# A change to a kernel

A Trainium2 kernel in raw Bass. Each change is traced through the code before it is run; then its result is given, and at the end why.

## The inputs

From the reference program:

~~~python
kernel_name = 'mk_seq_preln_d1_jaxref_r4_531247'
_drawn_inputs = setup_inputs
def setup_inputs(seed: int=0):
    np.random.seed(seed)
    _w = jnp.asarray
    def _L0_attn_setup():
        import jax, jax.numpy as jnp
        import numpy as np
        D_MODEL = 256
        NHEAD = 16
        HEAD_DIM = D_MODEL // NHEAD
        key = jax.random.key(seed)
        ks = jax.random.split(key, 5)
        s = 1.0 / np.sqrt(D_MODEL)
        x = jax.random.normal(ks[0], (4, 512, D_MODEL), dtype=jnp.float32)
        W_qkv = jax.random.uniform(ks[1], (D_MODEL, 3 * D_MODEL), jnp.float32, -s, s)
        b_qkv = jax.random.uniform(ks[2], (3 * D_MODEL,), jnp.float32, -s, s)
        W_out = jax.random.uniform(ks[3], (D_MODEL, D_MODEL), jnp.float32, -s, s)
        b_out = jax.random.uniform(ks[4], (D_MODEL,), jnp.float32, -s, s)
        return {'x': x, 'W_qkv': W_qkv, 'b_qkv': b_qkv, 'W_out': W_out, 'b_out': b_out}
    _L0_attn_in = _L0_attn_setup()
    def _L0_ffn_setup():
        import jax, jax.numpy as jnp
        import numpy as np
        B, L, D, H, E, TOP_K = (4, 512, 256, 1024, 8, 2)
        LN_EPS = 1e-05
        key = jax.random.key(seed)
        ks = jax.random.split(key, 8)
        x = jax.random.normal(ks[0], (B, L, D), dtype=jnp.float32)
        gate_w = jax.random.normal(ks[1], (D, E), dtype=jnp.float32) / np.sqrt(D)
        w1 = jax.random.normal(ks[2], (E, D, H), dtype=jnp.float32) / np.sqrt(D)
        b1 = jnp.zeros((E, H), dtype=jnp.float32)
        w2 = jax.random.normal(ks[3], (E, H, D), dtype=jnp.float32) / np.sqrt(H)
        b2 = jnp.zeros((E, D), dtype=jnp.float32)
        gamma = jnp.ones((D,), dtype=jnp.float32)
        beta = jnp.zeros((D,), dtype=jnp.float32)
        return {'x': x, 'gate_w': gate_w, 'w1': w1, 'b1': b1, 'w2': w2, 'b2': b2, 'gamma': gamma, 'beta': beta}
    _L0_ffn_in = _L0_ffn_setup()
    _d = {'L0_attn_x': _L0_attn_in['x'], 'L0_attn_W_qkv': _L0_attn_in['W_qkv'], 'L0_attn_b_qkv': _L0_attn_in['b_qkv'], 'L0_attn_W_out': _L0_attn_in['W_out'], 'L0_attn_b_out': _L0_attn_in['b_out'], 'L0_ffn_gate_w': _L0_ffn_in['gate_w'], 'L0_ffn_w1': _L0_ffn_in['w1'], 'L0_ffn_b1': _L0_ffn_in['b1'], 'L0_ffn_w2': _L0_ffn_in['w2'], 'L0_ffn_b2': _L0_ffn_in['b2'], 'L0_ffn_gamma': _L0_ffn_in['gamma'], 'L0_ffn_beta': _L0_ffn_in['beta']}
    _x0 = _d['L0_attn_x']
    _d['L0_attn_x'] = jax.random.normal(jax.random.fold_in(jax.random.key(seed), 1), (8, 512, 256), dtype=_x0.dtype)
    del _x0
    return _d
def setup_inputs(seed=0):
    import zlib
    import numpy as np
    out = dict(_drawn_inputs(seed))
    spreads = {'L0_ffn_b1': (0.0, 0.314),
     'L0_ffn_b2': (0.0, 0.1),
     'L0_ffn_gamma': (1.0, 0.2),
     'L0_ffn_beta': (0.0, 0.1)}
    factors = {}
    for name, (base, spread) in spreads.items():
        noise = np.random.default_rng([zlib.crc32(name.encode()), seed]).standard_normal(out[name].shape)
        drawn = base * np.exp(spread * noise) if base else spread * noise
        out[name] = jnp.asarray(drawn.astype(out[name].dtype))
    for name, factor in factors.items():
        out[name] = (out[name] * factor).astype(out[name].dtype)
    return out
~~~

## The kernel

This version passes the check below. Parts that the changes do not touch are left out, as marked.

~~~python
import math
from contextlib import ExitStack
import concourse.bass as bass
import concourse.mybir as mybir
ALU = mybir.AluOpType
ACT = mybir.ActivationFunctionType
AX = mybir.AxisListType
F32 = mybir.dt.float32
F16 = mybir.dt.float16
BF16 = mybir.dt.bfloat16
I32 = mybir.dt.int32
P = 128
NEG = -1.0e30
EPS = 1e-5
class Area:
    def __init__(self, base, start, end):
        self.base, self.at, self.end = base, start, end
    def take(self, words, dt=F32, **dims):
        a, self.at = self.at, self.at + words
        assert self.at <= self.end, (self.at, self.end)
        v = self.base[:, a:a + words]
        if dt != F32:
            v = v.bitcast(dt)
        if dims:
            names = list(dims)
            v = v.rearrange(f"p ({' '.join(names)}) -> p {' '.join(names)}", **{k: dims[k] for k in names[1:]})
        return v
class Once:
    def __init__(self, engine):
        self.engine, self.past = engine, {}
    def wait_ge(self, sem, value):
        if value > self.past.get(sem, 0):
            self.past[sem] = value
            self.engine.wait_ge(sem, value)
class Steps:
    def __init__(self, sem):
        self.sem, self.count = sem, 0
    def mark(self, instruction):
        instruction.then_inc(self.sem, 1)
        self.count += 1
        return self.count
def build(nc, t):
    B, T, D = t["L0_attn_x"].shape
    E, _, F = t["L0_ffn_w1"].shape
    HD = 16
    H = D // HD
    SCALE = HD ** -0.5
    KC = D // P
# ... lines 49 to 52 left out
    HG = 4
# ... lines 54 to 60 left out
    ROW = D + E
# ... lines 62 to 88 left out
    with ctx:
        sems = {}
        def sem(name):
            if name not in sems:
                sems[name] = ctx.enter_context(nc.semaphore(name))
            return sems[name]
# ... lines 95 to 102 left out
        slots_dram = dram("slot_tokens", (E * N, 1), I32)
        tops_dram = dram("tops_of_rows", (P, 5), F32)
        late_dram = dram("late_weights", (6, P, 2, HALF), F16)
        weights = ctx.enter_context(nc.sbuf_tensor("weights", [P, E * EW], F32))
# ... lines 107 to 113 stand in the diff
        upper_b = keep.take(P // 2, BF16)
        ones_b = keep.take(P // 2, BF16)
# ... lines 116 to 122 stand in the diff
        token_of = keep.take(NT, I32)
        spare_row = keep.take(LOCAL, I32)
        running = keep.take(E)
        b1_sb = keep.take(E * FC, e=E, c=FC)
        stat = keep.take(32)
        tops = keep.take(2 * 2 * E, m=2, h=2, e=E)
        qk_stat = keep.take(24)
        tile_f = keep.take(TILES)
        tile_of = keep.take(TILES, I32)
        taken = keep.take(E)
        so_far = [keep.take(E) for _ in PARTS[:ALL + 1]]
        slot_token = keep.take(CHUNKS_TO[TILES], I32)
        column_of = keep.take(TILES, I32)
        b1_now = [keep.take(FC) for _ in range(2)]
        share = keep.take(TC * E, c=TC, e=E)
        weight = [keep.take(TC) for _ in range(2)]
        weight_u = [keep.take(TC) for _ in range(2)]
        HEAD = keep.at
# ... lines 141 to 146 left out
        a2 = Area(arena, HEAD, WORDS)
        lent = Area(weights, (E - LATE) * EW, E * EW)
# ... lines 149 to 151 left out
        PT_AT, PT_LEN = (0, 640, 1024, 512), TT * (TT + 1) // 2 * P
        p_T = [area.take(HG * PT_LEN, h=HG, c=PT_LEN) for area in (lent, a2)]
# ... lines 154 to 160 left out
        o_inverse = [a2.take(T) for _ in range(KC)]
        sums = [a2.take(HG * TT) for _ in range(2)]
        turned = a2.take(KC * T, k=KC, t=T)
        x2 = a2.take(TT * D, t=TT, d=D)
        rows = a2.take(TT * D, t=TT, d=D)
# ... lines 166 to 186 left out
        before = a2.take(TT * E, t=TT, e=E)
        by_choice = a2.take(TT * TOPK * E, t=TT, k=TOPK, e=E)
        rank, chunk, row_base, slot_at = (a2.take(TT * TOPK, dt, t=TT, k=TOPK) for dt in (F32, I32, F32, F32))
        slot_index = [a2.take(TT * TOPK, I32, t=TT, k=TOPK) for _ in range(2)]
        counts = a2.take((TT + 1) * E)
        shares = a2.take(TT * E, t=TT, e=E)
        a1 = Area(weights, MIDDLE.start * EW, MIDDLE.stop * EW)
        x_in = [a1.take(TT * D, t=TT, d=D) for _ in range(4)]
        x_norm = [a1.take(TT * D, t=TT, d=D) for _ in range(2)]
        x_T = [a1.take(KC * T, k=KC, t=T) for _ in range(2)]
# ... lines 197 to 202 stand in the diff
        moments_1 = [a1.take(2 * TT * 6, t=2 * TT, s=6) for _ in range(2)]
        mean_var_1 = [a1.take(2 * TT * 2, t=2 * TT, s=2) for _ in range(2)]
        newton_1 = [[a1.take(2 * TT) for _ in range(4)] for _ in range(2)]
        a3 = Area(arena, W_AT, W_END)
        y = [a3.take(TC * D, c=TC, d=D) for _ in range(2)]
        left, tiles_int = a3.take(E), a3.take(E, I32)
        tiles_e, ends, starts, ones_e, newly, column_e, column_2, further, table_at = (a3.take(E) for _ in range(9))
        column_f = a3.take(max(n for _, n, _, _ in PARTS))
        chunks_int, odd = a3.take(E, I32), a3.take(E)
        ended = a3.take(max(n for _, n, _, _ in PARTS) * E, j=max(n for _, n, _, _ in PARTS), e=E)
        table = a3.take(2 * E * LOCAL, I32, e=E, c=2 * LOCAL)
        a4 = Area(arena, HEAD, STACKS_END)
# ... lines 215 to 219 left out
        a5 = Area(arena, STACKS_END, STACKS_END + HG * PT_LEN)
        h_high = a5.take(FC * TILE // 2, F16, c=FC, s=TILE)
        h_low = a5.take(FC * TILE // 2, F16, c=FC, s=TILE)
        b2_all = a5.take(E * D)
        weighed_b2 = [a5.take(TC * D, c=TC, d=D) for _ in range(2)]
# ... lines 225 to 250 left out
        def at(tick, stage, n):
            table_of.setdefault(tick, []).append((stage, n))
# ... lines 253 to 294 left out
        for i, base in enumerate(split_ticks):
# ... lines 296 to 302 left out
        for i in late_order:
            at(UNITS * UNIT - 4, "load_late", i)
        at(UNITS * UNIT + 3, "gelu_table", 0)
        ranked_at = {}
# ... lines 307 to 318 stand in the diff
            for step in range(13):
                at(base + 220 + 2 * step, "rsqrt", (b, step))
            at(base + 246, "shifts", b)
            for tt in range(TT):
# ... lines 323 to 331 left out
            at(base + 372, "gate", b)
# ... lines 333 to 384 left out
        TAKEN_BY = {"top_turn": "top_copy", "out_proj": "copy_out", "turn_x": "copy_x", "gate": "copy_gate",
                    "count": "copy_count"}
        uses, side, freed = [], {}, {"act_freed": 0, "exped": 0}
        for stage, n in timetable:
# ... lines 389 to 392 left out
            elif stage in TAKEN_BY:
                freed["act_freed"] += 1
                side[(stage, n)] = (len(uses), len(side) + 1)
                uses.append(((stage, n), (TAKEN_BY[stage], n), "act_freed", freed["act_freed"]))
# ... lines 397 to 408 left out
        last_turn = {bank: max(i for i in range(LAST_TURN + 1) if bank_of[i] == bank) for bank in TURNS}
# ... lines 410 to 416 left out
        def attention_left(bank):
            if bank in last_turn:
                return sem(uses[last_turn[bank]][2]), uses[last_turn[bank]][3]
            if bank == O_BANK:
                return sem("o_copied"), UNITS
            return sem("maxed"), M_SLOTS * UNITS
        def side_bank(stage, n):
            return turn_bank(side[(stage, n)][0])
        def side_out(stage, n):
            number = side[(stage, n)][0]
            return sem(uses[number][2]), uses[number][3]
        def side_made(stage, n):
            return side[(stage, n)][1]
# ... lines 430 to 444 left out
        def over_tiles(vec):
            return vec.unsqueeze(1).broadcast_to([P, TT, vec.shape[1]])
        def column(c, n):
            return c.unsqueeze(2).broadcast_to([P, TT, n])
        def rows_of(vector):
            return vector.partition_broadcast(P)
# ... lines 451 to 454 left out
        def tensor(pe):
# ... lines 456 to 466 left out
            def project(b):
# ... lines 468 to 471 left out
                for half in range(2):
                    for s in range(2):
                        tt = half * 2 + s
                        for k in range(KC):
                            m = pe.matmul(banks[:, (4, 7)[half], s * D:(s + 1) * D],
                                          x_T[b % 2][:, k, tt * P:(tt + 1) * P], w_qkv[:, k, 2 * D:3 * D],
                                          start=(k == 0), stop=(k == KC - 1))
                    m.then_inc(sem("v_made"), 1)
                for c in range(2 * KC):
                    number = 2 * KC * b + c
                    bank = banks[:, 5 + c % 2, :]
                    if number >= 2:
                        w.wait_ge(sem("qk_full"), number - 1)
                    for k in range(KC):
                        m = pe.matmul(bank, w_qkv[:, k, c * P:(c + 1) * P], x_T[b % 2][:, k, :],
# ... lines 487 to 506 left out
            def maxima_scores(u, slot, j):
                half = slice(HALF_ROWS * j, HALF_ROWS * j + TOPS_AT)
                bank = max_banks(u, slot)[:, j, :]
                blocks = (((0, 1, 0), (1, 1, 2 * P)) if slot == 4 else ((slot // 2, 3, 0),) if slot % 2 == 0 else
                          ((slot // 2, 2, 0), (slot // 2, 0, 3 * P)))
                for h, qt, to in blocks:
                    pe.matmul(bank[:, to:to + (qt + 1) * P], q_st[u % 4][half, h, qt * P:qt * P + P],
                              k_st[u % 4][half, h, 0:(qt + 1) * P], start=(to == 0), stop=False, skip_group_check=True)
            def maxima_masks(u, slot):
                for j in range(PAIR):
                    bank = max_banks(u, slot)[:, j, :]
                    if slot == 4:
                        masked = bank.rearrange("p (h k) -> p h k", h=2)[:, :, P:2 * P]
                    elif slot % 2 == 0:
                        masked = bank[:, 3 * P:T]
                    else:
                        masked = bank[:, 2 * P:T].rearrange("p (h k) -> p h k", h=2)
# ... lines 524 to 539 left out
                m.then_inc(sem("scored_T"), 1)
# ... lines 541 to 553 left out
            def turn_tops(bank):
                return pe.transpose(bank.bitcast(F16)[0:TOPS * HG * TT, 0:P],
# ... lines 556 to 560 left out
            def top_turn(u):
                w.wait_ge(sem("top_split"), u + 1)
                bank = take_side("top_turn", u)
                turn_tops(bank).then_inc(sem("side_made"), 1)
            def weigh(u, kt):
# ... lines 566 to 573 left out
                for h in range(HG):
                    a, width = PT_AT[kt], T - kt * P
                    m = pe.matmul(banks[32 * h:32 * h + 32, O_BANK, kt * P:T], v_and_ones(u, kt, h),
                                  p_T[u % 2][:, h, a:a + width], start=(kt == W_ORDER[0]), stop=(kt == W_ORDER[-1]),
                                  tile_position=(0, 32 * h))
                m.then_inc(sem("weighed"), 1)
# ... lines 580 to 591 stand in the diff
                bank = take_side("turn_x", (b, k))
                for tt in range(TT):
                    m = pe.transpose(bank[:, tt * P:(tt + 1) * P], rows[:, tt, k * P:(k + 1) * P], ident)
                m.then_inc(sem("side_made"), 1)
            def gate(b):
                w.wait_ge(*side_out("turn_x", (b, 1)))
                bank = take_side("gate", b)
                for tt in range(TT):
                    for k in range(KC):
                        m = pe.matmul(bank[:, tt * E:(tt + 1) * E], turned[:, k, tt * P:(tt + 1) * P], gate_w[:, k, :],
                                      start=(k == 0), stop=(k == KC - 1))
                m.then_inc(sem("side_made"), 1)
            def count(b):
                w.wait_ge(sem("chosen"), b + 1)
                bank = take_side("count", b)
                for tt in range(TT + 1):
                    terms = [(ones_b, s) for s in range(tt)] + ([(upper_b, tt)] if tt < TT else [])
                    for i, (which, s) in enumerate(terms):
                        m = pe.matmul(bank[:, tt * E:(tt + 1) * E], which, chosen[:, s, :],
                                      start=(i == 0), stop=(i == len(terms) - 1))
                m.then_inc(sem("side_made"), 1)
            def turn_tokens(j):
# ... lines 614 to 618 left out
                for k in range(KC):
                    for c in range(CHUNKS[j]):
                        m = pe.transpose(banks[:, 0, k * TILE + c * P:k * TILE + (c + 1) * P],
                                         gathered[j % 3][:, c, k * P:(k + 1) * P], ident)
# ... lines 623 to 626 left out
            def hidden(j, c2):
# ... lines 628 to 644 left out
                bank = banks[:, 1 + c2, :]
                for c in range(2):
                    f = (2 * c2 + c) * P
                    terms = [(k, wp, xp) for k in range(KC) for wp, xp in ((0, xh), (0, xl), (1, xh))]
                    for i, (k, wp, xp) in enumerate(terms):
                        m = pe.matmul(bank[:, c * TILE:c * TILE + WIDTH[j]], w1[:, k, wp, f:f + P],
# ... lines 651 to 653 left out
            def expert_out(j, pair):
# ... lines 655 to 659 left out
                bank = banks[:, 6, :]
                w.wait_ge(sem("late_in1"), 16 * (LENT - LATE_FIRST))
                w.wait_ge(sem("h_low"), FC // 2 * j + pair + 1)
                for c in range(CHUNKS[j]):
                    for f in (2 * pair, 2 * pair + 1):
                        for i, (hp, wp) in enumerate(((h_high, 0), (h_high, 1), (h_low, 0))):
                            m = pe.matmul(bank[:, c * D:(c + 1) * D], hp[:, f, c * P:(c + 1) * P],
# ... lines 667 to 679 left out
            for stage, n in timetable:
# ... lines 681 to 686 left out
                elif stage == "out_proj":
                    out_proj(*n)
                elif stage == "turn_x":
                    turn_x(*n)
                elif stage == "gate":
                    gate(n)
# ... lines 693 to 700 left out
        def scalar(act):
# ... lines 702 to 722 left out
            def turn(b):
                if b >= 2:
                    w.wait_ge(sem("qk_made"), 2 * KC * (b - 1))
                for k in range(KC):
                    w.wait_ge(sem("x_turned"), 2 * b + k + 1)
                    act.copy(x_T[b % 2][:, k, :], banks[:, (4, 7)[k], :]).then_inc(sem("xT"), 1)
# ... lines 729 to 751 left out
            def copy_tops(bank):
                return act.copy(top_T[0:TOPS * HG * TT, :], bank.bitcast(F16)[0:TOPS * HG * TT, 0:P])
            def exponentials(u, i):
                for s in range(2):
                    if u >= 2:
# ... lines 757 to 762 stand in the diff
                    h, kt, _ = blocks[0]
                    if kt == 2:
                        act.activation(p_T[u % 2][:, j:HG:PAIR, 2 * T:PT_LEN], bank.rearrange("p (h c) -> p h c", h=2),
                                       ACT.Exp, scale=EXP_SCALE).then_inc(sem("exped"), 1)
                    else:
                        act.activation(p_T[u % 2][:, PAIR * h + j, PT_AT[kt]:PT_AT[kt] + T], bank, ACT.Exp,
                                       scale=EXP_SCALE).then_inc(sem("exped"), 1)
            def top_copy(u):
                w.wait_ge(sem("side_made"), side_made("top_turn", u))
                w.wait_ge(sem("top_in"), 16 * PAIR * u)
                copy_tops(side_bank("top_turn", u)).then_inc(sem("act_freed"), 1)
            def copy_o(u):
                w.wait_ge(sem("weighed"), TT * (u + 1))
                if u > 0:
# ... lines 777 to 783 stand in the diff
                w.wait_ge(sem("shifts"), b + 1)
                if b > 0:
                    w.wait_ge(sem("rows_out"), 16 * b)
                    w.wait_ge(sem("side_made"), side_made("turn_x", (b - 1, 1)))
                else:
                    w.wait_ge(sem("spare_acc"), 16)
                m = act.activation(rows[:, tt, :], x2[:, tt, :], ACT.Identity, bias=shift[:, 1, tt:tt + 1],
# ... lines 791 to 793 left out
            def scale_sum(b, tt):
                m = act.activation(x2[:, tt, :], x2[:, tt, :], ACT.Identity, bias=shift[:, 0, tt:tt + 1],
                                   scale=one_more[:, tt:tt + 1])
                if tt == TT - 1:
                    m.then_inc(sem("summed"), 1)
            def gap_exp(b):
                w.wait_ge(sem("gap"), b + 1)
# ... lines 801 to 809 stand in the diff
                    w.wait_ge(sem("chosen"), b)
                act.copy(logit, side_bank("gate", b)[:, 0:TT * E].rearrange("p (t e) -> p t e", t=TT)).then_inc(
                    sem("act_freed"), 1)
            def copy_count(b):
                w.wait_ge(sem("side_made"), side_made("count", b))
                if b > 0:
                    w.wait_ge(sem("counted"), b)
                act.copy(counts, side_bank("count", b)[:, 0:(TT + 1) * E]).then_inc(sem("act_freed"), 1)
# ... lines 818 to 833 left out
                    w.wait_ge(sem("scored_T"), BANKS_A_UNIT * UNITS)
# ... lines 835 to 847 left out
            def weigh_b2(j):
# ... lines 849 to 854 left out
                for c in range(CHUNKS[j]):
                    m = act.activation(weighed_b2[j % 2][:, c, :], b2_all[:, bass.ds(expert * D, D)], ACT.Copy,
# ... lines 857 to 912 left out
        def vector(v):
            w = Once(v)
            own = Steps(sem("vector_steps"))
            def both(out, a, b, op):
# ... lines 917 to 925 stand in the diff
                if step == 1:
                    return v.tensor_scalar(y_.bitcast(I32), y_.bitcast(I32), -1.0, float(0x5F3759DF), ALU.mult, ALU.add)
                if step % 3 == 2:
# ... lines 929 to 960 left out
            def qk_scales():
                w.wait_ge(sem("w_qkv_in"), 48)
                for i in range(2):
                    v.tensor_reduce(Q_OWN[:, i:i + 1], w_qkv[:, :, i * D:(i + 1) * D], AX.XY, ALU.max,
# ... lines 965 to 968 left out
            def qk_scales_2():
                w.wait_ge(sem("qk_all"), 1)
                exponent, up = Q_TMP[:, 0:2].bitcast(I32), Q_TMP[:, 2:4].bitcast(I32)
                m = own.mark(v.scalar_tensor_tensor(Q_OWN[:, 0:2], Q_ALL[:, 0:2], float(D), Q_ALL[:, 2:4], ALU.mult,
                                                    ALU.add))
                w.wait_ge(own.sem, m)
                m = own.mark(v.tensor_scalar(exponent, Q_OWN[:, 0:2].bitcast(I32), 23, None, ALU.logical_shift_right))
# ... lines 976 to 981 left out
                own.mark(v.tensor_scalar(Q_SCALE.bitcast(I32), up, 23, None, ALU.logical_shift_left))
                m = own.mark(v.tensor_scalar(Q_UNDO.bitcast(I32), exponent, 23, None, ALU.logical_shift_left))
# ... lines 984 to 989 left out
            def project(b, following):
# ... lines 991 to 999 left out
                for c in range(2 * KC):
# ... lines 1001 to 1006 left out
                    both(qk_part[b % 2][c][:, 1, :], qk_full[number % 2], qk_part[b % 2][c][:, 0, :], ALU.subtract).then_inc(
# ... lines 1008 to 1015 left out
            def find_scales():
                w.wait_ge(sem("vectors_in"), 96)
# ... lines 1018 to 1022 left out
            def find_scales_2():
                w.wait_ge(sem("all_tops"), 16)
                root = math.ceil(math.sqrt(D))
# ... lines 1026 to 1031 left out
                m = own.mark(v.scalar_tensor_tensor(S_TOP[:, 3:4], S_TOP[:, 2:3], float(D), S_TOP[:, 0:1],
# ... lines 1033 to 1036 left out
                m = own.mark(v.tensor_scalar(S_TMP[:, 0:4].bitcast(I32), S_TOP[:, 0:4].bitcast(I32), 23, None,
                                             ALU.logical_shift_right))
                w.wait_ge(own.sem, m)
                m = own.mark(v.tensor_scalar(S_TMP[:, 0:4].bitcast(I32), S_TMP[:, 0:4].bitcast(I32), 80.0, 200.0,
                                             ALU.max, ALU.min))
                w.wait_ge(own.sem, m)
                own.mark(v.tensor_scalar(S_TMP[:, 4:8].bitcast(I32), S_TMP[:, 0:4].bitcast(I32), -1.0,
                                         float(127 * 2 + 14), ALU.mult, ALU.add))
                m = own.mark(v.tensor_scalar(S_TMP[:, 0:4].bitcast(I32), S_TMP[:, 0:4].bitcast(I32), -14.0, None, ALU.add))
                w.wait_ge(own.sem, m)
                own.mark(v.tensor_scalar(S_SCALE.bitcast(I32), S_TMP[:, 4:8].bitcast(I32), 23, None, ALU.logical_shift_left))
                m = own.mark(v.tensor_scalar(S_UNDO.bitcast(I32), S_TMP[:, 0:4].bitcast(I32), 23, None,
# ... lines 1049 to 1064 left out
                    m = v.tensor_reduce(out[:, :, slot // 2, 0], pair[:, :, 3 * P:T], AX.X, ALU.max, negate=True)
                m.then_inc(sem("maxed"), 1)
            def invert(u):
                w.wait_ge(sem(f"o_moved{u % 2}"), 32 * (u // 2 + 1))
# ... lines 1069 to 1083 stand in the diff
                for tt in range(TT):
                    norm_at[0] = own.mark(v.bn_aggr(mean_var[:, tt, :], moments[:, tt, :]))
            def rsqrt(b, step):
# ... lines 1087 to 1101 left out
            def gamma_last(b):
                w.wait_ge(sem("rows_scaled"), b + 1)
                m = own.mark(v.tensor_tensor(rows, rows, over_tiles(gamma), ALU.mult))
                w.wait_ge(own.sem, m)
                v.tensor_tensor(rows, rows, over_tiles(beta), ALU.add).then_inc(sem("beta_added"), 1)
            choose_at = [0]
            def choose(b, step):
                k, part = divmod(step, 6)
                top_, src, pick, order = (first, second)[k], (logit, g2)[k], choice[:, :, k, :], orders[:, :, k]
                if step == 0:
                    w.wait_ge(*side_out("gate", b))
# ... lines 1113 to 1118 left out
                elif part == 2:
                    i = both(g1, g1, over_tiles(prefer), ALU.mult)
# ... lines 1121 to 1127 left out
            def gate_gap(b):
                w.wait_ge(own.sem, choose_at[0])
                both(gap, second, first, ALU.subtract).then_inc(sem("gap"), 1)
# ... lines 1131 to 1152 left out
            def mark_chosen(b):
                w.wait_ge(own.sem, picked_at[0])
                if b > 0:
                    w.wait_ge(sem("side_made"), side_made("count", b - 1))
                both(chosen, choice[:, :, 0, :], choice[:, :, 1, :], ALU.add).then_inc(sem("chosen"), 1)
            def rank_of(b, step):
                if step > 0:
                    w.wait_ge(own.sem, route_at[0])
                if step == 0:
                    w.wait_ge(*side_out("count", b))
                    if b > 0:
                        w.wait_ge(sem("counted"), b)
                    else:
                        w.wait_ge(sem("numbers"), 1)
                    m = own.mark(both(before, counts[:, 0:TT * E].rearrange("p (t e) -> p t e", e=E), over_tiles(running),
# ... lines 1168 to 1194 left out
            def low_weights(i):
# ... lines 1196 to 1199 left out
                v.scalar_tensor_tensor(low, w_raw[raw_buffer[i]], SCALE_W[splits[i][1]], high, ALU.mult,
                                       ALU.subtract).then_inc(sem("w_low"), 1)
            laid_at = [0]
            def lay_out(i, step):
# ... lines 1204 to 1251 left out
                elif step == 12:
# ... lines 1253 to 1257 left out
                    own.mark(v.tensor_tensor(newly, ends, starts, ALU.subtract))
                    m = own.mark(v.tensor_tensor(
                        ended[:, 0:n, :], iota_16[:, 0:n].unsqueeze(2).broadcast_to([P, n, E]),
# ... lines 1261 to 1266 left out
                elif step == 14:
                    own.mark(v.tensor_scalar(own_tiles, own_tiles, float(E - 1), None, ALU.min))
                    m = own.mark(v.tensor_tensor(further[:, 0:E - 1], column_e[:, 1:E], column_e[:, 0:E - 1], ALU.subtract))
# ... lines 1270 to 1275 left out
                elif step == 17:
                    m = own.mark(v.scalar_tensor_tensor(column_f[:, 0:n], iota_16[:, 0:n], float(chunks), column_f[:, 0:n],
# ... lines 1278 to 1289 left out
            def turn_low(j):
                s, g = j % 2, gathered[j % 3]
                w.wait_ge(sem("xt_high"), j + 1)
                v.scalar_tensor_tensor(xt_low[s][:, :, 0:WIDTH[j]],
                                       banks[:, 0, :].rearrange("p (k s) -> p k s", k=KC)[:, :, 0:WIDTH[j]], SCALE_X,
                                       xt_high[s][:, :, 0:WIDTH[j]], ALU.mult, ALU.subtract).then_inc(sem("xt_low"), 1)
# ... lines 1296 to 1299 left out
                m = own.mark(v.scalar_tensor_tensor(
                    share[:, 0:n, :], iota_16[:, 0:E].unsqueeze(1).broadcast_to([P, n, E]), tile_f[:, j:j + 1],
                    g[:, 0:n, D:ROW],
# ... lines 1303 to 1309 left out
            def split_hidden(j, c2):
# ... lines 1311 to 1319 left out
                v.scalar_tensor_tensor(h_low[:, pair, width], h_32[r % 2][:, :, width], SCALE_H,
                                       h_high[:, pair, width], ALU.mult, ALU.subtract).then_inc(sem("h_low"), 1)
            def make_y(j):
# ... lines 1323 to 1328 left out
                for c in range(CHUNKS[j]):
                    m = v.scalar_tensor_tensor(y[s][:, c, :], banks[:, 6, c * D:(c + 1) * D],
                                               weight_u[s][:, c:c + 1], weighed_b2[s][:, c, :], ALU.mult, ALU.add)
                m.then_inc(sem("y_made"), 1)
            numbers()
# ... lines 1334 to 1346 left out
            for stage, n in timetable:
# ... lines 1348 to 1355 left out
                elif stage == "find_scales":
                    find_scales()
                elif stage == "find_scales_2":
# ... lines 1359 to 1366 stand in the diff
                    variance(n)
                elif stage == "rsqrt":
                    rsqrt(*n)
# ... lines 1370 to 1394 left out
        def gpsimd(g):
            w = Once(g)
            own = Steps(sem("pool_steps"))
            own.mark(g.memset(ident, 0.0))
            own.mark(g.memset(ident_h, 0.0))
            own.mark(g.memset(mask_b, 0.0))
            own.mark(g.memset(ones_b, 1.0))
            m = own.mark(g.memset(upper_b, 1.0))
            w.wait_ge(own.sem, m)
            g.affine_select(out=ident, in_=ident, compare_op=ALU.not_equal, fill=1.0, base=0, pattern=[[-1, P]],
                            channel_multiplier=1)
            g.affine_select(out=ident_h, in_=ident_h, compare_op=ALU.not_equal, fill=1.0, base=0, pattern=[[-1, P]],
                            channel_multiplier=1)
            g.affine_select(out=mask_b, in_=mask_b, compare_op=ALU.is_ge, fill=NEG, base=0, pattern=[[-1, P]],
# ... lines 1409 to 1416 stand in the diff
            g.partition_all_reduce(Q_ALL, Q_OWN, P, bass.bass_isa.ReduceOp.max).then_inc(sem("qk_all"), 1)
            g.memset(v_blocks[1][:, :, HG * HD:V_WIDE], 1.0)
            for s in range(4):
# ... lines 1420 to 1425 stand in the diff
                w.wait_ge(sem("maxed"), M_SLOTS * (u + 1))
                if u > 1:
                    w.wait_ge(sem("side_made"), side_made("top_turn", u - 1))
# ... lines 1429 to 1434 left out
                g.tensor_tensor(top_part[:, :, 1], top_small, top_part[:, :, 0], ALU.subtract).then_inc(sem("top_split"), 1)
            def divide(b, k):
# ... lines 1437 to 1439 left out
                g.tensor_tensor(o_inverse[k], o_dense[k], o_inverse[k], ALU.mult).then_inc(sem("o_divided"), 1)
# ... lines 1441 to 1450 left out
            def mask(u, part):
                p = p_T[u % 2]
                if part < 2:
                    w.wait_ge(sem("exped"), exp_use(u, 4 * part + 4))
# ... lines 1455 to 1457 left out
                    w.wait_ge(sem("exped"), exp_use(u, BANKS_A_UNIT))
                    areas = ((p[:, :, 2 * T:2 * T + P], [[0, HG], [1, P]]),)
                for area, pattern in areas:
                    m = g.affine_select(out=area, in_=area, compare_op=ALU.is_ge, fill=0.0, base=0, pattern=pattern,
                                        channel_multiplier=-1)
# ... lines 1463 to 1472 left out
                    w.wait_ge(sem("scored_T"), BANKS_A_UNIT * (UNITS - 2))
# ... lines 1474 to 1497 left out
            for stage, n in timetable:
                if stage == "mask":
                    mask(*n)
                elif stage == "top_split":
                    top_split(n)
                elif stage == "divide":
# ... lines 1504 to 1513 stand in the diff
                elif stage == "beta" and n < B - 2:
                    w.wait_ge(own.sem, m)
                    g.tensor_tensor(rows, rows, over_tiles(beta), ALU.add).then_inc(
# ... lines 1517 to 1523 left out
        def sync(sp):
            w = Once(sp)
            sp.dma_start(x_in[0][:, TT // 2:TT, :], x_rows(0)[:, TT // 2:TT, :]).then_inc(sem("x_first"), 16)
            sp.dma_start(w_qkv, t["L0_attn_W_qkv"].rearrange("(k p) n -> p k n", p=P)).then_inc(sem("w_qkv_in"), 16)
            bias = t["L0_attn_b_qkv"]
            sp.dma_start(b_qk, bias[0:2 * D].rearrange("(c p) -> p c", p=P), allow_slow_non_contiguous=True).then_inc(
                sem("w_qkv_in"), 16)
            sp.dma_start(b_v, rows_of(bias[2 * D:3 * D])).then_inc(sem("w_qkv_in"), 16)
# ... lines 1532 to 1538 stand in the diff
                         allow_slow_non_contiguous=True).then_inc(sem("vectors_in"), 16)
            sp.dma_start(slots_dram.rearrange("(e p c) o -> p e (c o)", e=E, p=P),
                         spare_row.unsqueeze(1).broadcast_to([P, E, LOCAL])).then_inc(sem("spare_slots"), 16)
            w.wait_ge(sem("rows_zero"), 1)
            sp.dma_start(rows_dram[N:N + P, 0:D], rows[:, 0, :]).then_inc(sem("spare_rows"), 16)
            sp.dma_start(rows_dram[N:N + P, D:ROW], rows[:, 1, 0:E]).then_inc(sem("spare_rows"), 16)
            for b in range(PARTS[0][0], B):
                sp.dma_start(rows_dram[b * T:(b + 1) * T, 0:D].rearrange("(t p) d -> p t d", p=P), rows).then_inc(
                    sem("spare_rows"), 16)
                sp.dma_start(rows_dram[b * T:(b + 1) * T, D:ROW].rearrange("(t p) e -> p t e", p=P),
                             rows[:, :, 0:E]).then_inc(sem("spare_rows"), 16)
            w.wait_ge(sem("spare_rows"), 32 * (B - PARTS[0][0] + 1))
            sp.dma_start(acc_dram[N:N + P, :], rows[:, 0, :]).then_inc(sem("spare_acc"), 16)
            def load_unit(u):
# ... lines 1553 to 1555 left out
                    w.wait_ge(sem("scored_T"), BANKS_A_UNIT * (u - 3))
# ... lines 1557 to 1559 left out
                for j in range(PAIR):
                    for stack, which, blocks in ((q_st[s], 0, (0, 2)), (k_st[s], 1, (1, 0))):
                        heads = qk_dram[which, b, g * HG + j:(g + 1) * HG:PAIR]
                        both_at, high_at = (HALF_ROWS * j + HD * block for block in blocks)
                        sp.dma_start(stack[both_at:both_at + 2 * HD, :, :],
                                     heads.rearrange("h s d t -> (s d) h t")).then_inc(sem(f"qk_in{s}"), 16)
                        sp.dma_start(stack[high_at:high_at + HD, :, :],
                                     heads[:, 0].rearrange("h d t -> d h t")).then_inc(sem(f"qk_in{s}"), 16)
            def load_v(u):
# ... lines 1569 to 1573 left out
                sp.dma_start(v_blocks[u % 2][:, :, 0:HG * HD],
                             v_dram[b].rearrange("(t p) h d -> p t (h d)", p=P)[
                                 :, :, g * HG * HD:(g + 1) * HG * HD]).then_inc(sem(f"v_in{u % 2}"), 16)
            def keep_o(u):
# ... lines 1578 to 1580 left out
                sp.dma_start(o_dram[u % 2], o_raw).then_inc(sem("o_kept"), 16)
            def move_o(u):
# ... lines 1583 to 1590 left out
                sp.dma_start(o_dense[k][HG * HD * half:HG * HD * (half + 1), :], heads[:, 0:HD, :]).then_inc(
                    sem(f"o_moved{u % 2}"), 16)
                sp.dma_start(sums[u % 2], heads[:, HD, :].rearrange("h (a c) -> h a c", c=HG * TT)).then_inc(
                    sem(f"o_moved{u % 2}"), 16)
            def keep_inverse(u):
# ... lines 1596 to 1598 left out
                sp.dma_start(inverse_dram[u % 2].rearrange("h (a c) -> (h a) c", c=HG * TT), sums[u % 2]).then_inc(
                    sem(f"inverse_kept{u % 2}"), 16)
            def move_inverse(u):
# ... lines 1602 to 1604 left out
                if b > 0:
                    w.wait_ge(sem("side_made"), side_made("out_proj", (b - 1, 1)))
                sp.dma_start(o_inverse[k][HG * HD * half:HG * HD * (half + 1), :],
                             inverse_dram[u % 2].unsqueeze(1).broadcast_to([HG, HD, T])).then_inc(
                    sem(f"inverse_moved{u % 2}"), 16)
            def load_raw(i, e_, m_, k_):
# ... lines 1611 to 1615 left out
                sp.dma_start(
# ... lines 1617 to 1619 left out
            def load_late(i, e_, m_, k_):
                w.wait_ge(sem("weighed"), TT * (UNITS - 1))
                w.wait_ge(sem("w_stored"), 32 * LENT)
                sp.dma_start(w_16[:, e_, m_, k_, :, :], late_dram[i]).then_inc(sem(f"late_in{m_}"), 16)
            def store_weights(i):
                w.wait_ge(sem("w_low"), i + 1)
                for s_, part in enumerate(parts_of(i)):
                    sp.dma_start(late_dram[i, :, s_, :], part).then_inc(sem("w_stored"), 16)
            def load_again(b):
# ... lines 1629 to 1632 left out
                sp.dma_start(x2, t["L0_attn_x"][b].rearrange("(t p) d -> p t d", p=P)).then_inc(sem("x_again"), 16)
            def load_table(i):
# ... lines 1635 to 1640 left out
                sp.dma_start(table[:, :, 0:LOCAL], slots_dram.rearrange("(e p c) o -> p e (c o)", e=E, p=P)).then_inc(
                    sem("table_in"), 16)
            def top_in(u):
                if u > 0:
                    w.wait_ge(*side_out("top_turn", u))
# ... lines 1646 to 1652 left out
            for b in range(B):
                if b == B - 1:
                    top_in(0)
                for c in range(2 * KC):
# ... lines 1657 to 1663 left out
                    for s in range(2):
                        sp.dma_start(qk_dram[which, b, head:head + P // HD, s, :, :], qk_part[b % 2][c][:, s, :]).then_inc(
# ... lines 1666 to 1670 left out
            for stage, n in timetable:
# ... lines 1672 to 1693 left out
                elif stage == "b2":
                    w.wait_ge(sem("weighed"), TT * UNITS)
                    sp.dma_start(b2_all, rows_of(t["L0_ffn_b2"].rearrange("e d -> (e d)"))).then_inc(sem("b2_in"), 16)
                elif stage == "load_again":
                    load_again(n)
                elif stage == "keep_tops":
                    w.wait_ge(sem("own_tops"), 1)
                    sp.dma_start(tops_dram, S_TMP[:, 0:5]).then_inc(sem("tops_kept"), 16)
                elif stage == "spread_tops":
                    w.wait_ge(sem("tops_kept"), 16)
                    sp.dma_start(all_rows_tops, tops_dram.rearrange("q c -> (q c)").partition_broadcast(P)).then_inc(
# ... lines 1705 to 1713 left out
                elif stage == "acc_out":
                    w.wait_ge(sem("summed"), n + 1)
                    sp.dma_start(acc_dram[n * T:(n + 1) * T, :].rearrange("(t p) d -> p t d", p=P), x2).then_inc(
# ... lines 1717 to 1742 left out
~~~

## The check

Each version is built for the chip and then run in the instruction-level simulator with its race detector on. The run must end, and the outputs must be finite and agree with the reference within bounds. A version can fail by a data race, a semaphore race, a deadlock, NaN or inf, wrong values, a read of memory that it has not written, or a refusal by the build. The simulator fills memory that was never written with NaN and refuses most reads of bytes that still belong to an earlier tile.

## Change 1, to the kernel above

~~~diff
--- before.py
+++ after.py
@@ -107,7 +107,7 @@
         WORDS = 20440
         arena = ctx.enter_context(nc.sbuf_tensor("arena", [P, WORDS], F32))
         banks = ctx.enter_context(nc.psum_tensor("banks", [P, 8, 512], F32))
-        keep = Area(arena, 0, 3088)
+        keep = Area(arena, 0, 3088 + D // 2)
         ident = keep.take(P)
         ident_h = keep.take(P // 2, F16)
         mask_b = keep.take(P // 2, BF16)
@@ -116,7 +116,8 @@
         prefer = keep.take(E)
         gamma = keep.take(D)
         beta = keep.take(D)
-        b_out = keep.take(D)
+        scratch = keep.take(D)
+        b_out = keep.take(D // 2, BF16)
         w_out = keep.take(KC * D, k=KC, n=D)
         gate_w = keep.take(KC * E, k=KC, e=E)
         iota_16 = keep.take(P // 2, F16)
@@ -197,6 +198,9 @@
         w_qkv = a1.take(KC * 3 * D, k=KC, n=3 * D)
         b_qk = a1.take(2 * KC)
         b_v = a1.take(D)
+        bias_all = p_T[1][:, 0, 0:D]
+        bias_rest = [p_T[1][:, 0, (1 + i) * D:(2 + i) * D] for i in range(2)]
+        bias_part = [p_T[1][:, 0, 3 * D + i * D // 2:3 * D + (i + 1) * D // 2].bitcast(BF16) for i in range(3)]
         qk_full = [a1.take(T) for _ in range(2)]
         qk_part = [[a1.take(2 * T // 2, F16, s=2, t=T) for _ in range(2 * KC)] for _ in range(2)]
         v_out = [a1.take(TT * D, t=TT, d=D), x2]
@@ -307,12 +311,10 @@
         for b in range(B):
             base = (b + 1) * NG * UNIT
             at(base + 142, "load_again", b)
-            at(base + 186, "with_bias", b)
             base += 78 if b == B - 1 else 8
             for half in range(2):
                 at(base + 175 + 12 * half, "out_proj", (b, half))
                 at(base + 181 + 12 * half, "copy_out", (b, half))
-                at(base + 193 + 12 * half, "add_out", (b, half))
             for tt in range(TT):
                 at(base + 196 + 3 * tt + 9 * (tt // 2), "moments", (b, tt))
             at(base + 218, "variance", b)
@@ -580,12 +582,16 @@
             def out_proj(b, half):
                 w.wait_ge(sem("o_divided"), KC * (b + 1))
                 w.wait_ge(sem("vectors_in"), 96)
+                w.wait_ge(sem("bias_parts_in"), 48)
+                w.wait_ge(sem("x_again"), 16 * (b + 1))
                 bank = take_side("out_proj", (b, half))
                 for s in range(2):
                     tt = 2 * half + s
+                    out = bank[:, s * D:(s + 1) * D]
                     for k in range(KC):
-                        m = pe.matmul(bank[:, s * D:(s + 1) * D], o_inverse[k][:, tt * P:(tt + 1) * P], w_out[:, k, :],
-                                      start=(k == 0), stop=(k == KC - 1))
+                        pe.matmul(out, o_inverse[k][:, tt * P:(tt + 1) * P], w_out[:, k, :], start=(k == 0), stop=False)
+                    pe.matmul(out, ident, x2[:, tt, :], start=False, stop=False)
+                    m = pe.matmul(out, ones_b[0:3, :], b_out[0:3, :], start=False, stop=True)
                 m.then_inc(sem("side_made"), 1)
             def turn_x(b, k):
                 w.wait_ge(sem("beta_added"), b + 1)
@@ -757,6 +763,7 @@
                         w.wait_ge(sem("weighed"), TT * (u - 1))
                     else:
                         w.wait_ge(sem("tops"), 2 * 2 * LATE)
+                        w.wait_ge(sem("bias_parts_in"), 48)
                     j, blocks = E_USES[2 * i + s]
                     w.wait_ge(sem("scored_T"), exp_use(u, 2 * i + s) + 1)
                     bank = turn_bank(first_use[("combo", (u, i))] + s)
@@ -777,7 +784,8 @@
                     w.wait_ge(sem("o_kept"), 16 * u)
                 act.copy(o_raw, banks[:, O_BANK, :]).then_inc(sem("o_copied"), 1)
             def copy_x(b, k):
-                w.wait_ge(sem("out_added"), KC * b + k + 1)
+                if b > 0:
+                    w.wait_ge(sem("side_made"), side_made("gate", b - 1))
                 w.wait_ge(sem("side_made"), side_made("turn_x", (b, k)))
                 act.copy(turned[:, k, :], side_bank("turn_x", (b, k))).then_inc(sem("act_freed"), 1)
             def scale_rows(b, tt):
@@ -801,9 +809,9 @@
                 act.activation(gap, gap, ACT.Exp).then_inc(sem("gate_exp"), 1)
             def copy_out(b, half):
                 w.wait_ge(sem("side_made"), side_made("out_proj", (b, half)))
-                if b > 0:
-                    w.wait_ge(sem("side_made"), side_made("gate", b - 1))
-                act.copy(turned[:, half, :], side_bank("out_proj", (b, half))).then_inc(sem("act_freed"), 1)
+                act.copy(x2[:, 2 * half:2 * half + 2, :],
+                         side_bank("out_proj", (b, half)).rearrange("p (s d) -> p s d", s=2)).then_inc(
+                    sem("act_freed"), 1)
             def copy_gate(b):
                 w.wait_ge(sem("side_made"), side_made("gate", b))
                 if b > 0:
@@ -917,9 +925,9 @@
                 return v.scalar_tensor_tensor(out, a, 1.0, b, ALU.mult, op)
             def numbers():
                 w.wait_ge(sem("consts"), 1)
-                v.tensor_copy(iota_16, b_out[:, 0:P].bitcast(I32))
+                v.tensor_copy(iota_16, scratch[:, 0:P].bitcast(I32))
                 v.memset(running, 0.0)
-                v.tensor_copy(prefer, b_out[:, P:P + E].bitcast(I32)).then_inc(sem("numbers"), 1)
+                v.tensor_copy(prefer, scratch[:, P:P + E].bitcast(I32)).then_inc(sem("numbers"), 1)
             def rsqrt_step(step, s, y_, u_):
                 if step == 0:
                     return v.tensor_scalar(y_.bitcast(I32), s.bitcast(I32), 1, None, ALU.logical_shift_right)
@@ -1069,15 +1077,9 @@
                 if u >= 2:
                     w.wait_ge(sem(f"inverse_kept{u % 2}"), 16 * (u // 2))
                 v.reciprocal(sums[u % 2], sums[u % 2]).then_inc(sem("inverted"), 1)
-            def add_out(b, half):
-                w.wait_ge(sem("with_bias"), b + 1)
-                w.wait_ge(*side_out("out_proj", (b, half)))
-                own_x = x2[:, 2 * half:2 * half + 2, :]
-                v.tensor_tensor(own_x, turned[:, half, :].rearrange("p (s d) -> p s d", s=2), own_x,
-                                ALU.add).then_inc(sem("out_added"), 1)
             norm_at = [0]
             def moments_of(b, tt):
-                w.wait_ge(sem("out_added"), KC * b + tt // 2 + 1)
+                w.wait_ge(*side_out("out_proj", (b, tt // 2)))
                 norm_at[0] = own.mark(v.bn_stats(moments[:, tt, :], x2[:, tt, :]))
             def variance(b):
                 w.wait_ge(own.sem, norm_at[0])
@@ -1359,8 +1361,6 @@
                     find_scales_2()
                 elif stage == "low_weights":
                     low_weights(n)
-                elif stage == "add_out":
-                    add_out(*n)
                 elif stage == "moments":
                     moments_of(*n)
                 elif stage == "variance":
@@ -1409,8 +1409,8 @@
                             channel_multiplier=1)
             g.affine_select(out=upper_b, in_=upper_b, compare_op=ALU.is_gt, fill=0.0, base=0, pattern=[[1, P]],
                             channel_multiplier=-1)
-            g.iota(b_out[:, 0:P].bitcast(I32), [[1, P]], base=0, channel_multiplier=0)
-            g.iota(b_out[:, P:P + E].bitcast(I32), [[-1, E]], base=E, channel_multiplier=0)
+            g.iota(scratch[:, 0:P].bitcast(I32), [[1, P]], base=0, channel_multiplier=0)
+            g.iota(scratch[:, P:P + E].bitcast(I32), [[-1, E]], base=E, channel_multiplier=0)
             g.iota(spare_row, [[0, LOCAL]], base=N, channel_multiplier=1)
             g.iota(token_of, [[P, NT]], base=0, channel_multiplier=1).then_inc(sem("consts"), 1)
             w.wait_ge(sem("qk_own"), 1)
@@ -1420,6 +1420,19 @@
                 g.memset(q_st[s], 0.0)
                 m = g.memset(k_st[s], float(2 ** SHIFT))
             m.then_inc(sem("memory_set"), 1)
+            w.wait_ge(sem("vectors_in"), 96)
+            m = own.mark(g.tensor_copy(bias_part[0], bias_all))
+            w.wait_ge(own.sem, m)
+            m = own.mark(g.tensor_tensor(bias_rest[0], bias_all, bias_part[0], ALU.subtract))
+            w.wait_ge(own.sem, m)
+            m = own.mark(g.tensor_copy(bias_part[1], bias_rest[0]))
+            w.wait_ge(own.sem, m)
+            m = own.mark(g.tensor_tensor(bias_rest[1], bias_rest[0], bias_part[1], ALU.subtract))
+            w.wait_ge(own.sem, m)
+            m = own.mark(g.tensor_copy(bias_part[2], bias_rest[1]))
+            w.wait_ge(own.sem, m)
+            for i in range(3):
+                g.dma_start(b_out[i:i + 1, :], bias_part[i][i:i + 1, :]).then_inc(sem("bias_parts_in"), 16)
             w.wait_ge(sem("tops"), 2 * 2 * LATE)
             g.memset(v_blocks[0][:, :, HG * HD:V_WIDE], 1.0).then_inc(sem("ones_set"), 1)
             def top_split(u):
@@ -1504,10 +1517,6 @@
                     divide(*n)
                 elif stage == "place":
                     place(*n)
-                elif stage == "with_bias":
-                    w.wait_ge(sem("x_again"), 16 * (n + 1))
-                    w.wait_ge(sem("vectors_in"), 96)
-                    g.tensor_tensor(x2, x2, over_tiles(b_out), ALU.add).then_inc(sem("with_bias"), 1)
                 elif stage == "gamma" and n < B - 2:
                     w.wait_ge(sem("rows_scaled"), n + 1)
                     m = own.mark(g.tensor_tensor(rows, rows, over_tiles(gamma), ALU.mult))
@@ -1532,7 +1541,7 @@
             w.wait_ge(sem("numbers"), 1)
             sp.dma_start(gamma, rows_of(t["L0_ffn_gamma"])).then_inc(sem("vectors_in"), 16)
             sp.dma_start(beta, rows_of(t["L0_ffn_beta"])).then_inc(sem("vectors_in"), 16)
-            sp.dma_start(b_out, rows_of(t["L0_attn_b_out"])).then_inc(sem("vectors_in"), 16)
+            sp.dma_start(bias_all, rows_of(t["L0_attn_b_out"])).then_inc(sem("vectors_in"), 16)
             sp.dma_start(w_out, t["L0_attn_W_out"].rearrange("(k p) n -> p k n", p=P)).then_inc(sem("vectors_in"), 16)
             sp.dma_start(gate_w, t["L0_ffn_gate_w"].rearrange("(k p) e -> p k e", p=P)).then_inc(sem("vectors_in"), 16)
             sp.dma_start(b1_sb, t["L0_ffn_b1"].rearrange("e (c p) -> p e c", p=P),
~~~

### Trace

1. Hunks in order.
   - `keep` limit grows by `D // 2` = 128 words. `scratch` takes 256 words, and `b_out` becomes `keep.take(D // 2, BF16)`.
   - `bias_all`, `bias_rest` and `bias_part` alias columns of `p_T[1][:, 0, :]`.
   - Timetable: `with_bias` and `add_out` are dropped.
   - `out_proj`: waits on `bias_parts_in` and `x_again`, plus two more matmuls per `s`.
   - `exponentials`: `bias_parts_in` wait for u < 2.
   - `copy_x`: `out_added` wait replaced by gate(b-1). `copy_out` now writes `x2`.
   - `numbers` and the iotas use `scratch`.
   - Vector: `add_out` removed, and `moments_of` waits on `side_out`.
   - Pool: three-way bias split and three DMAs added, `with_bias` removed.
   - Sync: the bias lands in `bias_all`.

2. Shapes of the aliases. D = 256, T = 512, TT = 4, so PT_LEN = 10*128 = 1280 F32 words. `bias_all` is columns 0..255. `bias_rest` is 256..511 and 512..767. `bias_part[i]` starts at 768 + 128i, the last ending at 1152, and each 128-word slice bitcasts to 256 bf16. All are disjoint and inside the 1280 columns of head 0.

3. Space. Growth in `keep` is scratch 256 + b_out 128 - old 256 = 128 words, exactly the raise of its limit, so that assert holds as before. HEAD rises by 128 words (512 bytes), and `a2` must still end by WORDS = 20440. Several `a2.take` lines and the definitions of W_AT and STACKS_END are left out, so the total cannot be formed. The printed lines show no overflow.

4. Does anything read `scratch` or `b_out` before it is written? Pool iotas write `scratch[:, 0:P]` and `scratch[:, P:P + E]`, then `consts`; Vector's `numbers` waits on `consts` and reads the same two ranges. PE reads `b_out[0:3, :]`, and the three DMAs write rows 0, 1 and 2, 256 bf16 each. PE waits for 48 = 3*16, the full total, so no partial count can satisfy it. The remaining rows of `b_out` are never read.

5. Pool split. `w.wait_ge(sem("vectors_in"), 96)` covers gamma, beta, bias_all, w_out, gate_w and b1: six increments of 16, so the bias has landed. Each of the five Pool operations is marked and waited on before the next, and the last before the DMAs. Operands are all SBUF, which Pool may use. Source and destination of each DMA are bf16 rows on the same partition, so no cast or partition move occurs. Three bf16 parts keep about 24 bits of the bias.

6. Can this new Pool wait hang? Sync issues the six loads after `numbers`, which needs only Vector's first routine and Pool's earlier `consts`. Those loads stand before `rows_zero` in Sync's order. Pool signals `memory_set` before it waits, so stack loads are not held. ACT's wait in `exponentials` needs only this Pool code. No cycle shows.

7. Could `p_T[1]` be written while the bias parts are still there? The first printed writer is `exponentials` at u = 1. `Once` takes the 48 wait at u = 0 on ACT, ahead of u = 1 on the same queue. Pool reached its DMAs only after waiting for its reads, and 48 means the DMA reads ended. `mask` follows `exped`, and `a5` aliases come much later. Whether a left-out early user shares this area cannot be seen; the Pool wait on `tops` is consistent with staging in `lent`, where `p_T[0]` lies.

8. `out_proj` matmuls. For each `s`: k = 0 starts, k = 1 continues, then `ident` [128,128] times `x2[:, tt, :]` [128,256] fp32, then `ones_b[0:3, :]` [3,128] against [3,256] bf16 with stop. All four write the same 128 partitions and 256 columns. Group s = 0 stops before s = 1 starts, so the second start's clearing of has_written bits, which the Trainium skill's PSUM page says spans the whole bank per quadrant, cuts no open group. The sum per column is projection + x + three bias parts, the old value. `ident` and `ones_b` come from Pool before `consts`, and the Pool chain to `bias_parts_in` follows them.

9. `x2` ordering, b = 0, half 0: PE waits for `x_again` 16, reads tiles 0 and 1, and increments `side_made`. ACT's `copy_out` waits for that and writes `x2[:, 0:2, :]`. Meanwhile half 1 on PE reads tiles 2 and 3, which are disjoint. For b = 7, `x_again` is 128; half 1 ends with ACT writing tiles 2 and 3. The view "p (s d) -> p s d" gives [128,2,256] on both sides. ACT may read PSUM.

10. `moments_of`: tt = 0 and 1 wait for the act_freed count of (b,0), tt = 2 and 3 for (b,1). `side_out` is ACT's increment on `copy_out`, not PE's, so x2 is written before `bn_stats`. `scale_rows` waits on `shifts`, which follows these moments, and `scale_sum` comes in the same ACT chain. `acc_out` waits on `summed`. The guard inside `load_again` is left out and unchanged; its new PE reader finishes before `copy_out`, hence before `summed`.

11. Removed waits. `with_bias` made Pool wait on vectors_in 96, needed for gamma and beta; the startup wait now does that. `out_added` protected `turned` from `copy_x` while Vector read it, but Vector no longer reads `turned`. What remains is gate(b-1) on PE, and `copy_x` waits for its `side_made`. `copy_out` dropped that gate wait because it no longer touches `turned`.

12. Is there a hang at PE's `x_again`? `load_again` sits at base+142, `out_proj` at base+183 or later (base+253 for the last b). Sync's load therefore stands ahead in the timetable, and the old code already held Vector on the same load through `with_bias`. `TAKEN_BY` still pairs out_proj with copy_out, so the act_freed counts stay.

13. Weighing. No printed line gives a race, hang or wrong sum. The riskiest access is ACT's overwrite of `x2` beside PE's identity reads, closed by `w.wait_ge(sem("side_made"), side_made("out_proj", (b, half)))`. The temporary bias in `p_T[1]` is closed by the 48 wait in `exponentials`. What remains is the unseen `a2` total and unseen aliases. The forecast is a pass.

Verdict before the run: it passes the check (chance of passing: 82 in 100).

### Result

The version passed the check. It also gave the right result on a Trainium2 chip.

## Why change 1 passed

A near version failed with a data race:

~~~text
RaceCondition: Single-core race (core 0)
WRITE(arena) without proper synchronization with prior op READ(arena) that updates bias_parts_in to 16, but this WRITE only waited on bias_parts_in >= 0. The prior op is SDMA packets on SWDGE queue 0 (qPoolDynamic) engines 0,1,2,3,4,5,6,7,8,9,10,11,12,13,14,15 (#0 on engine 0).
Prior Instruction I-25637 :  PL DMACopy wait:S[pool_steps]>=10 out=[dt.bfloat16@arena_set+2320:[[40880, 1], [16, 16], [1, 16]]] in=[dt.bfloat16@arena_set+14472:[[40880, 1], [16, 16], [1, 16]]] queue=qPoolDynamic mode=Copy oob_is_err=True cce_op=AluOpType.bypass single_packet=False ant_dge_precooked=False  update:S[bias_parts_in]+=16
[cut]
~~~

From that version to this one:

~~~diff
--- before.py
+++ after.py
@@ -764,4 +764,5 @@
                     else:
                         w.wait_ge(sem("tops"), 2 * 2 * LATE)
+                        w.wait_ge(sem("bias_parts_in"), 48)
                     j, blocks = E_USES[2 * i + s]
                     w.wait_ge(sem("scored_T"), exp_use(u, 2 * i + s) + 1)
~~~

The weak place is the staging of the bias. `bias_part` lies in `p_T[1][:, 0, :]`, and three Pool DMAs read it asynchronously into `b_out`. `exponentials` reuses those bytes at u = 1.

What keeps it right is `w.wait_ge(sem("bias_parts_in"), 48)` in the branch for u < 2. ACT first meets it at u = 0, and its queue is strict FIFO. The three DMAs give 3 × 16 = 48, so only the full total shows that every read has ended. Pool's own reads finished before the DMAs were issued.

The near version differs by that one line. Its message names I-25637, a Pool DMA that waits for `pool_steps` 10 (five marked memsets plus five split steps) and adds 16 to `bias_parts_in`. The write waited on `bias_parts_in >= 0`, so it did not wait for these DMAs. The printed part of the message does not name the writer; the line that mends it stands in `exponentials`, whose first write to these columns is at u = 1. In that version the PE's wait in `out_proj` does not order ACT's earlier write.

The rule comes from the DMA skill page: only the full increment shows that a DMA has finished. The message shows the checker holding the write to that DMA's semaphore.

The other new overwrite, `copy_out` into `x2`, waits for the PE's `side_made`.

The trace in hindsight. Step 7 decided it: it named the write into `p_T[1]` at u = 1 and the 48 wait that ACT takes at u = 0, and that wait is what the near version lacks. Step 13 ranked the `x2` overwrite above this one; the near version's failure shows the staging to be a live hazard, while no run shown here tests `x2` without its wait.

Step 3 left the `a2` total open, and step 7 left early users of that area to unseen lines and put the `a5` aliases much later without a printed line that orders them; step 10 did the same with the guard in `load_again`. The pass settles these for the build and the simulator, and the chip gave the right result too.

To carry over. When a change stages data in a borrowed buffer and a DMA copies it out, check that the buffer's next writer is ordered after the full count of those DMAs, by its own wait or behind an engine that has waited for it; a wait on the engine that reads the copy does not by itself order that writer.
